# A change to a kernel

A Trainium2 kernel in raw Bass. Each change is traced through the code before it is run; then its result is given, and at the end why.

## The inputs

From the reference program:

~~~python
kernel_name = 'mk_macaron_d2_jaxref_r8_f7df9a'
~~~

The reference program's inputs, by name, type and shape:

~~~text
L0_attn_x: float32 [2, 1024, 256]
L0_attn_ln1_g: float32 [256]
L0_attn_ln1_b: float32 [256]
L0_attn_ln2_g: float32 [256]
L0_attn_ln2_b: float32 [256]
L0_attn_tm_decay: float32 [256]
L0_attn_tm_first: float32 [256]
L0_attn_tm_mk: float32 [1, 1, 256]
L0_attn_tm_mv: float32 [1, 1, 256]
L0_attn_tm_mr: float32 [1, 1, 256]
L0_attn_Wk: float32 [256, 256]
L0_attn_Wv: float32 [256, 256]
L0_attn_Wr: float32 [256, 256]
L0_attn_Wo: float32 [256, 256]
L0_attn_cm_mk: float32 [1, 1, 256]
L0_attn_cm_mr: float32 [1, 1, 256]
L0_attn_Wkey: float32 [1024, 256]
L0_attn_Wval: float32 [256, 1024]
L0_attn_Wcr: float32 [256, 256]
L0_ffn_gate_w: float32 [256, 8]
L0_ffn_w_gate: float32 [8, 256, 176]
L0_ffn_w_up: float32 [8, 256, 176]
L0_ffn_w_down: float32 [8, 176, 256]
L0_ffn_sw_gate: float32 [256, 352]
L0_ffn_sw_up: float32 [256, 352]
L0_ffn_sw_down: float32 [352, 256]
L1_attn_W_in: float32 [768, 256]
L1_attn_b_in: float32 [768]
L1_attn_W_out: float32 [256, 256]
L1_attn_b_out: float32 [256]
L1_ffn_gate_w: float32 [256, 32]
L1_ffn_wg: float32 [32, 256, 96]
L1_ffn_wu: float32 [32, 256, 96]
L1_ffn_wd: float32 [32, 96, 256]
L1_ffn_sg: float32 [256, 192]
L1_ffn_su: float32 [256, 192]
L1_ffn_sd: float32 [192, 256]
~~~

## The kernel

This version passes the check below. Parts that the changes do not touch are left out, as marked.

~~~python
import math
from contextlib import ExitStack
import concourse.bass as bass
from concourse import mybir
F32 = mybir.dt.float32
F32R = mybir.dt.float32r
I32 = mybir.dt.int32
ACT = mybir.ActivationFunctionType
ALU = mybir.AluOpType
AX = mybir.AxisListType
P = 128
D = 256
KD = D // P
BATCH, SEQ = 2, 1024
NTOK = BATCH * SEQ
BT = 512
NB = NTOK // BT
NT = BT // P
TT = NTOK // P
# ... lines 20 to 26 left out
HALVED = (0, 1)
class Layer:
    def __init__(self, experts, top, width, parts):
        self.E, self.K, self.H, self.parts = experts, top, width, parts
# ... lines 31 to 40 left out
LY = [Layer(8, 2, 176, 2), Layer(32, 6, 96, 1)]
LAYER = [LY[0], LY[0], LY[1], LY[1]]
PAIR0 = [0, LY[0].PAIRS, 2 * LY[0].PAIRS, 2 * LY[0].PAIRS + LY[1].PAIRS]
GATHER0 = [0, NB * LY[0].NG, 2 * NB * LY[0].NG, 2 * NB * LY[0].NG + NB * LY[1].NG]
SH0, SH1 = 3, 2
CW0 = 3 * D
H1 = LY[1].H
# ... lines 48 to 53 left out
SETS = ["k1", "k1p", "k2", "q1", "q1p", "ss", "q2", "rn", "v1", "v2"]
WCOL = {"k1": 0, "k1p": 1, "k2": 2, "q1": 3, "q1p": 4, "q2": 5, "v1": 6, "v2": 7}
TAKEN = {"k1": 1, "k1p": 2, "q1": 3, "q1p": 4, "rn": 5, "v1": 6, "v2": 7}
# ... lines 57 to 59 left out
        self.first, self.last = c == 0, c == n - 1
# ... lines 61 to 88 left out
def program(nc, x_in, w0s, w0e, wsq, wa0, w1, wsh1, win, wout, gate0, gate1, vecs, rope, bcol, brow, ident_in, tri_in, cvec_in, xd, yd, out):
# ... lines 90 to 106 left out
    with ExitStack() as ctx:
# ... lines 108 to 115 left out
        graw = [sb("graw0", [P, KD, 8], F32), sb("graw1", [P, KD, 32], F32)]
# ... lines 117 to 146 left out
        xnt = sb("xnt", [P, TT, D], F32)
# ... lines 148 to 156 left out
        W0E = sb("W0E", [P, LY[0].E, LY[0].EW], F32)
# ... lines 158 to 161 left out
        hid = sb("hid", [P, 2, 2, LY[0].H], F32)
# ... lines 163 to 170 left out
        hi_end = wh_at + 4 * LY[0].E * LY[0].EW
        W0H = sb("W0H", [P, LY[0].E, LY[0].EW], F32R, wh_at)
        W0L = sb("W0L", [P, LY[0].E, LY[0].EW], F32R, r1_at)
# ... lines 174 to 177 left out
        SR = sb("SR", [P, 2, NT, D], F32, tb_at)
# ... lines 179 to 209 left out
        assert halves_at >= wsq_at and halves_at >= w_at + 2 * 4 * 4 * LY[1].EW
# ... lines 211 to 216 left out
        WE = inside("WE", [P, LY[1].E * LY[1].EW], F32)
# ... lines 218 to 220 left out
        X2 = [sb(f"X2_{b}", [P, KD, BT], F32, (ring_at, tb_at)[b // 2] + b % 2 * KD * BT * 4) for b in range(NB)]
# ... lines 222 to 249 left out
        assert upto[0] <= tb_at
        XH[3, 0] = ring
        XH[3, 2] = sb("XH3_2", [P, 2, KD, BT], F32R, qt_at - 2 * KD * BT * 4)
# ... lines 253 to 259 stand in the diff
        def norm_bank(n):
            return A_BANK if n + 3 >= NB else B_BANK
        def freed(f, q):
            return max(q - 1, PAIR0[f]) if twofold(f, q) else q
        def up_bank(f, q):
# ... lines 265 to 271 stand in the diff
        def halves(ch):
            if ch.kind == "s0":
                at = lambda part, a, n: W0S[:, (2 * ch.c + part) * CW0 + a:(2 * ch.c + part) * CW0 + a + n]
# ... lines 275 to 302 left out
        class NormSems:
            def __init__(self, name, parts=("hi", "lo")):
                self.var, self.inv, self.scale = sem(name + "_var"), sem(name + "_inv"), sem(name + "_scale")
                self.rows, self.turned = sem(name + "_rows"), sem(name + "_turned")
                if "hi" in parts:
                    self.hi = sem(name + "_hi")
                if "lo" in parts:
                    self.lo = sem(name + "_lo")
        F_NORM = [NormSems(f"nf{f}") for f in range(4)]
        T1_NORM, T2_NORM, AT_NORM = NormSems("nt1", ()), NormSems("nt2"), NormSems("nat", ("hi",))
        class RouteSems:
            def __init__(self):
                self.logits = sem("rt_logits")
                self.zed = sem("rt_zed")
                self.score = sem("rt_score")
                self.mask = sem("rt_mask")
                self.ranked = sem("rt_ranked")
                self.slots = sem("rt_slots")
# ... lines 321 to 324 left out
        class ChunkSems:
            def __init__(self):
# ... lines 327 to 329 left out
                self.hi = sem("ck_hi")
# ... lines 331 to 333 left out
        class TileSems:
            def __init__(self):
# ... lines 336 to 341 left out
                self.hturned = sem("tl_hturned")
# ... lines 343 to 395 left out
        RT, CK, TL, A0, A1 = RouteSems(), ChunkSems(), TileSems(), Mix0Sems(), AttnSems()
# ... lines 397 to 408 left out
        def _(sp):
# ... lines 410 to 421 left out
            rows, left = NTOK, LY[0].ROWS
            while left:
                n = min(rows, left)
                sp.dma_start(xd[0][LY[0].ROWS - left:LY[0].ROWS - left + n], x_in[0:n]).then_inc(filled, 16)
                left -= n
            sp.dma_start(W0E[:], w0e).then_inc(w0e_in, 16)
            sp.dma_start(WSQ[:, 0:4 * SQW], wsq[:, 0:4 * SQW]).then_inc(wsq_in, 16)
# ... lines 429 to 435 stand in the diff
                    sp.dma_start(pairs_of(yd[f // 2])[q - q0][:, 0:m], yo[:, q % Y_RING, 0:m]).then_inc(TL.sent[q % Y_RING], 16)
                sp.wait_ge(scattered[f], 16 * NB * ly.NG)
                for i in range(ly.PAIRS):
# ... lines 439 to 443 left out
                    if between:
                        between(i)
                    if i >= behind:
                        send(q - behind)
                for q in range(q1 - behind, q1):
# ... lines 449 to 456 left out
            for r in range(LY[1].ROWS // NTOK):
# ... lines 458 to 468 left out
            def expert_group(g):
                n = 4 * LY[1].EW
# ... lines 471 to 486 left out
            for t in range(TT):
                sp.wait_ge(g_used, GATHER0[3] + (t + 1) * LY[1].K)
# ... lines 489 to 491 left out
        def _(pool):
# ... lines 493 to 510 left out
            def scatter_tile(f, t):
                ly = LAYER[f]
                b = t // NT
                if t == 0 and f % 2 == 0:
                    pool.wait_ge(filled, 16 * sum(-(-LY[l].ROWS // NTOK) for l in range(f // 2 + 1)))
                if t % NT == 0:
                    pool.wait_ge(RT.slots, NB * f + b + 1)
                    pool.wait_ge(F_NORM[f].rows, NT * (b + 1))
                for k in range(ly.K):
                    nc.gpsimd.indirect_dma_start(xd[f // 2][:, :], bass.IndirectOffsetOnAxis(ap=slot_of[:, t, k:k + 1], axis=0),
                                                 xnt[:, t, :], None).then_inc(scattered[f], 16)
# ... lines 522 to 543 left out
            def expert_low(l, e):
                pool.wait_ge(ew_hi, LY[0].E * l + e + 1)
                nc.gpsimd.tensor_tensor(W0L[:, e, :], W0E[:, e, :], W0H[:, e, :].bitcast(F32), ALU.subtract).then_inc(ew_lo, 1)
            for e in range(LY[0].E):
                expert_low(0, e)
# ... lines 549 to 565 left out
            for s in range(1, STAGES):
# ... lines 567 to 591 left out
                        channel_weights(h)
                if b1 + 1 < NB:
                    inverse_lead(b1 + 1)
                if 0 <= r < NB:
# ... lines 596 to 606 stand in the diff
                    inverse(F_NORM[2], t // NT)
            scatter_tile(2, 0)
            gather(1, 10)
            scatter_tile(2, 1)
# ... lines 611 to 626 left out
        def _(pe):
            mm = nc.tensor.matmul
            def turn(norm, b, src, bank):
                pe.wait_ge(norm.rows, NT * (b + 1))
                for k in range(KD):
                    for a in range(NT):
                        last = nc.tensor.transpose(ps[:, bank + k, a * P:(a + 1) * P], src[:, b * NT + a, k * P:(k + 1) * P], ident[:, :])
                last.then_inc(norm.turned, 1)
            def logits(f, b, bank):
                ly = LAYER[f]
                pe.wait_ge(F_NORM[f].lo, b + 1)
                for a in range(NT):
                    terms = [(x, g, k) for x, g in ((0, 0), (0, 1), (1, 0)) for k in range(KD)]
                    for i, (x, g, k) in enumerate(terms):
                        last = mm(ps[:, bank, a * ly.E:(a + 1) * ly.E], XH[f, b][:, x, k, a * P:(a + 1) * P], gsplit[f // 2][:, g, k, :],
                                  start=(i == 0), stop=(i == len(terms) - 1))
                last.then_inc(RT.logits, 1)
            def rank(f, b, bank):
                E = LAYER[f].E
                pe.wait_ge(RT.mask, NB * f + b + 1)
                now, nxt = prefix[b % 2], prefix[(b + 1) % 2]
                ranks = ps[:, bank, 0:NT * E].rearrange("p (t e) -> p t e", t=NT)
                mm(ranks, tri[:, :], mask[:, :, 0:E], start=True, stop=False)
                mm(ranks, ones, now[:, :, 0:E], start=False, stop=True)
                half = lambda n: half_page[:, :].broadcast_to([P, n])
                upto = ps[:, bank, NT * E:(2 * NT - 1) * E].rearrange("p (t e) -> p t e", t=NT - 1)
                mm(upto, ones, now[:, 1:NT, 0:E], start=True, stop=False)
                mm(ps[:, bank, NT * E:(2 * NT - 1) * E], ones, half((NT - 1) * E), start=False, stop=True)
                mm(ps[:, bank, (2 * NT - 1) * E:2 * NT * E], ones, nxt[:, 0, 0:E], start=True, stop=False)
                mm(ps[:, bank, (2 * NT - 1) * E:2 * NT * E], ones, half(E), start=False, stop=True).then_inc(RT.ranked, 1)
            def expert_row(f, bank):
                pe.wait_ge(RT.ecol, f + 1)
                mm(ps[0:1, bank, 0:P], ecol[:, 13:14], ident[:, :], start=True, stop=True).then_inc(RT.erow, 1)
            def gate_up(ch, ahead):
# ... lines 661 to 670 left out
                for old in ahead:
# ... lines 672 to 675 left out
                gate, up, _ = halves(ch)
                for u, w in enumerate((gate, up)):
# ... lines 678 to 680 left out
                    for i, (l, r) in enumerate(terms):
                        last = mm(ps[0:ch.H, ch.bank + u, :], l, r, start=(i == 0), stop=(i == len(terms) - 1))
                last.then_inc(CK.gu, 1)
            def down(ch):
                if ch.first:
                    pe.wait_ge(CK.sum, ch.group)
                    for h in range(2):
                        mm(ps[:, YB + h, :], one[64:P, 0:1].broadcast_to([64, P]), tri[64:P, 0:64].unsqueeze(1).broadcast_to([64, 8, 64]), start=True, stop=False)
                pe.wait_ge(CK.lo, ch.i + 1)
                w = halves(ch)[2]
                for a in range(NT):
                    for i, (ph, pw) in enumerate(((0, 0), (0, 1), (1, 0))):
                        last = mm(ps[:, YB + a // 2, (a % 2) * D:(a % 2 + 1) * D], HL_of[ch.kind][0:ch.H, ph, ch.i % 2, a * P:(a + 1) * P], w[pw],
# ... lines 694 to 716 left out
            def tiles(f, beside=None, ahead=None, between=None):
                ly = LAYER[f]
                q0, q1 = PAIR0[f], PAIR0[f] + ly.PAIRS
# ... lines 720 to 723 left out
                def turned(q):
                    pe.wait_ge(TL.landed[q % X_RING], 16 * (q // X_RING + 1))
                    pe.wait_ge(TL.xT, q)
                    if f in HALVED:
# ... lines 728 to 733 left out
                def hturned(q):
                    pe.wait_ge(TL.hid, q + 1)
                    pe.wait_ge(TL.hT, q)
                    if f in HALVED:
                        pe.wait_ge(TL.hlo, q)
                    for a in range(ly.tiles_in(q - q0)):
                        for c in range(ly.parts):
                            n = a * ly.parts + c
                            last = nc.tensor.transpose(ps[0:ly.part, hth, n * P:(n + 1) * P],
                                                       hid[:, q % 2, a, c * ly.part:(c + 1) * ly.part], ident[:, :])
                    last.then_inc(TL.hturned, 1)
                def up(q):
                    i = q - q0
                    if i == 0:
                        if f < 2:
                            pe.wait_ge(ew_lo, ly.E * (f + 1))
                        else:
                            pe.wait_ge(w1_in, 16 * 8)
                    if i % 2 == 0:
                        next_experts(f, q)
                    pe.wait_ge(TL.xT, q + 1)
                    pe.wait_ge(TL.hid, freed(f, q))
                    bank = up_bank(f, q)
                    if f in HALVED:
                        pe.wait_ge(TL.xlo, q + 1)
                        for a in range(ly.tiles_in(i)):
                            for k in range(KD):
                                at = bass.ds(expert[2 * q + a] + k * 2 * ly.H, 2 * ly.H)
                                dst = ps[:, bank + a, 0:2 * ly.H]
                                mm(dst, xTh[:, q % 2, a, k, :], flat_hi[:, at], start=(k == 0), stop=False)
                                mm(dst, xTh[:, q % 2, a, k, :], flat_lo[:, at], start=False, stop=False)
                                last = mm(dst, xTl[f][:, q % 2, a, k, :], flat_hi[:, at], start=False, stop=(k == KD - 1))
                        last.then_inc(TL.gu, 1)
                        return
                    for a in range(ly.tiles_in(i)):
                        for k in range(KD):
                            dst = ps[:, bank, a * 2 * ly.H:(a + 1) * 2 * ly.H]
                            last = mm(dst, xT[:, q % 2, a, k, :], flat[:, bass.ds(expert[2 * q + a] + k * 2 * ly.H, 2 * ly.H)],
                                      start=(k == 0), stop=(k == KD - 1))
# ... lines 773 to 779 stand in the diff
                        for a in range(ly.tiles_in(q - q0)):
                            for c in range(ly.parts):
                                at = bass.ds(expert[2 * q + a] + ly.down_at + c * D, D)
                                dst, n = ps[:, ty, a * D:(a + 1) * D], a * ly.parts + c
                                mm(dst, hTh[0:ly.part, q % 2, n, :], flat_hi[0:ly.part, at], start=(c == 0), stop=False)
                                mm(dst, hTh[0:ly.part, q % 2, n, :], flat_lo[0:ly.part, at], start=False, stop=False)
                                last = mm(dst, hTl[f][q % 2][0:ly.part, n, :], flat_hi[0:ly.part, at], start=False, stop=(c == ly.parts - 1))
                        last.then_inc(TL.down, 1)
                        return
                    for a in range(ly.tiles_in(q - q0)):
                        for c in range(ly.parts):
                            last = mm(ps[:, ty, a * D:(a + 1) * D], hT[0:ly.part, q % 2, a * ly.parts + c, :],
                                      flat[0:ly.part, bass.ds(expert[2 * q + a] + ly.down_at + c * D, D)],
                                      start=(c == 0), stop=(c == ly.parts - 1))
                    last.then_inc(TL.down, 1)
                pe.wait_ge(RT.emap, f + 1)
                turned(q0)
# ... lines 797 to 823 stand in the diff
                def turned(b):
                    if b:
                        pe.wait_ge(F_NORM[0].hi, b)
                    turn(F_NORM[0], b, xnt, B_BANK)
                def first_logits(b):
                    pe.wait_ge(F_NORM[0].hi, b + 1)
                    if b:
                        pe.wait_ge(RT.zed, b)
                    E = LY[0].E
                    x = XP[b]
                    for a in range(NT):
                        for k in range(KD):
                            last = mm(ps[:, A_BANK, a * E:(a + 1) * E], x[:, k, a * P:(a + 1) * P], graw[0][:, k, :], start=(k == 0), stop=(k == KD - 1))
                    last.then_inc(RT.logits, 1)
                def ranked(b):
                    if b:
                        pe.wait_ge(RT.slots, b)
                    rank(0, b, A_BANK + 1)
                def chunk(k):
                    if k == 2:
                        pe.wait_ge(F_NORM[0].hi, NB)
# ... lines 845 to 866 left out
                        expert_row(0, A_BANK)
                for ch in chunks[-2:]:
                    down(ch)
# ... lines 870 to 887 stand in the diff
            def route_between(i):
                if i in (13, 17):
                    route_logits(i // 4 - 3)
                if i in (14, 18):
                    route_rank(i // 4 - 3)
            def prepare2():
# ... lines 894 to 903 left out
                pe.wait_ge(RT.slots, NB * 2 + NB)
                expert_row(2, A_BANK)
            def project(b, i, src, done, ready):
                pe.wait_ge(ready, b + 1)
                for m in range(KD):
                    for k in range(KD):
                        last = mm(ps[:, A_BANK + m, :], square(i, k, m * P, P), src[:, k, :], start=(k == 0), stop=(k == KD - 1))
                last.then_inc(done, 1)
            def to_rows(b, i, src, done, ready, bank):
                pe.wait_ge(ready, b + 1)
                for a in range(NT):
                    for k in range(KD):
                        last = mm(ps[:, bank + a // 2, (a % 2) * D:(a % 2 + 1) * D], src[:, k, a * P:(a + 1) * P], square(i, k, 0, D),
                                  start=(k == 0), stop=(k == KD - 1))
                last.then_inc(done, 1)
            def lead_in(i):
                if i == 15:
                    pe.wait_ge(wsq_in, 16)
                    turn(T1_NORM, 0, xnt, A_BANK)
# ... lines 923 to 932 left out
            def mixing():
# ... lines 934 to 937 left out
                def lagging(lag):
                    while len(stream) > lag:
                        down(stream.pop(0))
                for s in range(1, STAGES):
# ... lines 942 to 944 left out
                    for j in range(max(8, len(chunks))):
                        if j < len(chunks):
                            step(chunks[j])
                        if j == 0 and t1:
                            pe.wait_ge(A0.xa, b1)
                            turn(T1_NORM, b1, xnt, A_BANK)
                        if j == 1 and t2:
                            if b2 > 0:
                                pe.wait_ge(A0.sr, b2)
                            turn(T2_NORM, b2, xnt, B_BANK)
# ... lines 955 to 960 left out
                        if j == 5 and nn:
# ... lines 962 to 965 left out
                            else:
                                pe.wait_ge(A0.xa, NB)
                                if n > 1:
                                    pe.wait_ge(RT.score, NB + n)
                            turn(F_NORM[1], n, xnt, norm_bank(n))
                        if j == 5 and rr:
# ... lines 972 to 974 left out
                            rank(1, r, B_BANK + 1)
# ... lines 976 to 982 left out
                        if j == 7 and t2:
# ... lines 984 to 987 left out
                            if rr:
                                pe.wait_ge(RT.slots, NB + r + 1)
                            pe.wait_ge(wsq_in, 32)
                            to_rows(b2, WCR, M[2], A0.psr, A0.crm, B_BANK)
                        lagging(LAG)
                for d, ch in enumerate(DRAIN):
                    if d == SH0 + 1:
                        pe.wait_ge(RT.slots, NB + NB - 1)
                        pe.wait_ge(A0.sr, NB)
                    step(ch)
                    if d == 1:
                        pe.wait_ge(RT.slots, NB + NB - 2)
                        pe.wait_ge(A0.sr, NB)
                        rank(1, NB - 2, B_BANK + 1)
                    if d == 3:
                        turn(F_NORM[1], NB - 1, xnt, A_BANK)
                    if d == 4:
                        logits(1, NB - 1, A_BANK)
                    if d == 7:
                        rank(1, NB - 1, A_BANK + 1)
                    lagging(LAG)
                lagging(0)
            def attend(s, n0, n1):
                for n in range(n0, n1):
# ... lines 1012 to 1020 left out
                    if name == "ss":
                        pe.wait_ge(A1.squares, g + 1)
                        for a in range(NT):
                            for k in range(KD):
                                last = mm(ps[:, bank, a:a + 1], SQ[:, k, a * P:(a + 1) * P], one[:, 0:1].bitcast(F32), start=(k == 0), stop=(k == KD - 1))
                    elif name == "rn":
                        pe.wait_ge(A1.rn, g + 1)
                        for a in range(NT):
                            last = mm(ps[:, bank, a * P:(a + 1) * P], RN[:, a:a + 1].broadcast_to([P, P]), ident[:, :], start=True, stop=True)
                    else:
                        if name == "k1":
                            pe.wait_ge(AT_NORM.hi, g + 1)
                            pe.wait_ge(att_in, 16 * 6)
                        w = WCOL[name] * P
                        for k in range(KD):
                            last = mm(ps[:, bank, :], WIN[:, k, w:w + P], XF[:, j, k, :], start=(k == 0), stop=(k == KD - 1))
                    last.then_inc(A1.made, 1)
            def project_out(s):
# ... lines 1039 to 1041 left out
                for h in range(ST // 2):
                    for i in range(2):
                        a = ((2 * h + i) % NT) * P
                        dst = ps[:, h, i * D:(i + 1) * D]
                        for k in range(KD):
                            last = mm(dst, QT[:, h // 2, k, a:a + P], WSH[:, k, :], start=(k == 0), stop=(k == KD - 1))
                    last.then_inc(A1.y, 1)
            def logits_of(b):
                pe.wait_ge(F_NORM[3].hi, b + 1)
                E = LY[1].E
                if b:
                    pe.wait_ge(RT.score, NB * 3 + b)
                for a in range(NT):
                    for k in range(KD):
                        last = mm(ps[:, A_BANK + 1, a * E:(a + 1) * E], X32[:, k, a * P:(a + 1) * P], graw[1][:, k, :], start=(k == 0), stop=(k == KD - 1))
                last.then_inc(RT.logits, 1)
            def next_turn(b):
                if b:
                    pe.wait_ge(F_NORM[3].lo, b)
                turn(F_NORM[3], b, xnt, B_BANK)
            def next_rank(b):
                if b:
                    pe.wait_ge(RT.slots, NB * 3 + b)
                rank(3, b, A_BANK)
            def first_turns(i):
                if i == 44:
                    turn(AT_NORM, 0, xnt, B_BANK)
                if i == 55:
                    pe.wait_ge(AT_NORM.hi, 1)
                    turn(AT_NORM, 1, xnt, B_BANK)
            def window():
                n = len(SETS)
                attend(0, 0, 2 * n)
                pe.wait_ge(AT_NORM.hi, 2)
                turn(AT_NORM, 2, xnt, B_BANK)
                project_out(0)
                pe.wait_ge(AT_NORM.hi, 3)
# ... lines 1079 to 1088 left out
                turn(AT_NORM, 3, xnt, B_BANK)
# ... lines 1090 to 1093 left out
                pe.wait_ge(AT_NORM.hi, 4)
# ... lines 1095 to 1101 left out
                pe.wait_ge(RT.slots, NB * 3 + NB)
# ... lines 1103 to 1111 left out
            pe.wait_ge(RT.slots, NB + NB)
# ... lines 1113 to 1123 left out
        def _(act):
            fn = nc.scalar.activation
            def std(norm, b):
                act.wait_ge(norm.var, b + 1)
                fn(rs[:, 3, tiles_of(b)], rs[:, 0, tiles_of(b)], ACT.Sqrt).then_inc(norm.inv, 1)
            def rows(norm, b, src):
                act.wait_ge(norm.scale, b + 1)
                for a in range(NT):
                    t = b * NT + a
                    fn(xnt[:, t, :], src[:, a, :], ACT.Identity, bias=rs[:, 2, t:t + 1], scale=rs[:, 1, t:t + 1]).then_inc(norm.rows, 1)
            def high(f, b, bank):
                act.wait_ge(F_NORM[f].turned, b + 1)
                fn(XH[f, b][:, 0], ps[:, bank:bank + 2, :], ACT.Copy).then_inc(F_NORM[f].hi, 1)
            def score(f, b, bank):
                E = LAYER[f].E
                if f < 2:
                    act.wait_ge(RT.zed, NB * f + b + 1)
                    fn(sc[:, tiles_of(b), 0:E], sc[:, tiles_of(b), 0:E], ACT.Exp).then_inc(RT.score, 1)
                else:
                    act.wait_ge(RT.logits, NB * f + b + 1)
                    fn(sc[:, tiles_of(b), 0:E], ps[:, bank, 0:NT * E].rearrange("p (t e) -> p t e", t=NT), ACT.Sigmoid).then_inc(RT.score, 1)
            def silu(ch):
# ... lines 1146 to 1148 left out
                fn(S_of[ch.kind][0:ch.H, ch.i % 2, :], ps[0:ch.H, ch.bank, :], ACT.Silu).then_inc(CK.silu, 1)
            def hidden(ch):
# ... lines 1151 to 1156 left out
                fn(HL_of[ch.kind][0:ch.H, 0, ch.i % 2, :], S_of[ch.kind][0:ch.H, ch.i % 2, :], ACT.Copy).then_inc(CK.hi, 1)
# ... lines 1158 to 1164 left out
            def expert_high(l, e):
                if e == 0:
                    act.wait_ge(w0e_in, 16 * (l + 1))
                    if l == 1:
                        act.wait_ge(CK.down, RUN["c", NB - 1][0][-1].i + 1)
                if l == 0 and e == 6:
                    act.wait_ge(CK.gu, RUN["s", 0, 0][0][-1].i + 1)
                fn(W0H[:, e, :], W0E[:, e, :], ACT.Copy).then_inc(ew_hi, 1)
            def first_prepare():
# ... lines 1174 to 1176 left out
                def plain(b):
                    act.wait_ge(F_NORM[0].turned, b + 1)
                    fn(XP[b][:, :, :], ps[:, B_BANK:B_BANK + 2, :], ACT.Copy).then_inc(F_NORM[0].hi, 1)
                def split_high(b):
                    act.wait_ge(F_NORM[0].hi, b + 1)
                    fn(XH[0, b][:, 0], XP[b][:, :, :], ACT.Copy).then_inc(x_split, 1)
# ... lines 1183 to 1190 left out
                score(0, 0, A_BANK)
# ... lines 1192 to 1194 left out
                score(0, 1, A_BANK)
                plain(2)
                silu(chunks[0])
                score(0, 2, A_BANK)
# ... lines 1199 to 1201 left out
                score(0, 3, A_BANK)
                for k in range(1, len(chunks)):
# ... lines 1204 to 1208 left out
                    if 3 <= k < 3 + LY[0].E:
                        expert_high(0, k - 3)
                hidden(chunks[-1])
            def routed_rows(b):
# ... lines 1213 to 1219 stand in the diff
                    act.wait_ge(CK.gu, RUN["s", 2, b - 2][0][-1].i + 1)
                fn(XH[2, b][:, 0], X2[b][:, :, :], ACT.Copy).then_inc(x_split, 1)
            def route_between(i):
                if i in (13, 17):
                    route_plain(i // 4 - 3)
            def route_beside(i):
# ... lines 1226 to 1237 stand in the diff
                route_split(0)
                shared(2, 0)
                route_split(1)
# ... lines 1241 to 1247 stand in the diff
                route_split(3)
                shared(2, 3)
            def tiles(f, beside=None, between=None):
                ly = LAYER[f]
                q0, q1 = PAIR0[f], PAIR0[f] + ly.PAIRS
                hth = THT if f < 2 else 2
                def turned(q):
# ... lines 1255 to 1258 left out
                    rows_at = xTh if f in HALVED else xT
                    fn(rows_at[:, q % 2, 0:m].rearrange("p a k t -> p (a k t)"), ps[:, TX, 0:m * D], ACT.Copy).then_inc(TL.xT, 1)
                def hturned(q):
                    act.wait_ge(TL.hturned, q + 1)
                    if q >= 2:
                        act.wait_ge(TL.down, q - 1)
                    n_h = ly.tiles_in(q - q0) * ly.parts * P
                    rows_at = hTh if f in HALVED else hT
                    fn(rows_at[0:ly.part, q % 2].rearrange("p a t -> p (a t)")[:, 0:n_h], ps[0:ly.part, hth, 0:n_h], ACT.Copy).then_inc(TL.hT, 1)
                def finished(q):
                    act.wait_ge(TL.down, q + 1)
                    if q >= Y_RING:
                        act.wait_ge(TL.sent[q % Y_RING], 16 * (q // Y_RING))
                    m = ly.tiles_in(q - q0)
                    fn(yo[:, q % Y_RING, 0:m].rearrange("p a d -> p (a d)"), ps[:, down_bank(f, q), 0:m * D], ACT.Copy).then_inc(TL.y, 1)
                def gate(q):
                    act.wait_ge(TL.gu, q + 1)
                    if q >= 2:
                        act.wait_ge(TL.hturned, q - 1)
                    m = ly.tiles_in(q - q0)
                    bank = up_bank(f, q)
                    if f < 2:
                        src = ps[:, bank:bank + m, 0:ly.H]
                    else:
                        src = ps[:, bank, 0:2 * m * ly.H].rearrange("p (a u h) -> p a u h", a=m, u=2)[:, :, 0, :]
                    fn(hid[:, q % 2, 0:m, 0:ly.H], src, ACT.Silu).then_inc(TL.silu, 1)
                turned(q0)
# ... lines 1286 to 1307 stand in the diff
                if b >= 2:
                    act.wait_ge(A0.xx, b - 1)
                for a in range(first, end):
                    t = b * NT + a
                    fn(XA[:, b % 2, a, :], XT[:, t, :], ACT.Identity, bias=lead[:, 4, a:a + 1], scale=lead[:, 2, a:a + 1])
                    fn(xnt[:, t, :], XT[:, t, :], ACT.Identity, bias=lead[:, 5, a:a + 1], scale=lead[:, 3, a:a + 1]).then_inc(T1_NORM.rows, 1)
            def affine(norm, b, which, gain, shift, bank, free, done):
                if b:
                    act.wait_ge(free, b)
                if b % 2:
                    fn(Hb[which][:, :, 0:1], Hb[which][:, :, BT:BT + 1], ACT.Copy).then_inc(A0.edge[which], 1)
                else:
                    fn(Hb[which][:, :, 0:1], zeros[:, :].unsqueeze(2), ACT.Copy).then_inc(A0.edge[which], 1)
                act.wait_ge(norm.turned, b + 1)
                act.wait_ge(A0.edge[which], b + 1)
                for k in range(KD):
                    last = fn(Hb[which][:, k, 1:BT + 1], ps[:, bank + k, :], ACT.Identity, bias=col(shift, k), scale=col(gain, k))
                last.then_inc(done, 1)
            def first_values(b1):
# ... lines 1327 to 1330 left out
                for k in range(KD):
                    last = fn(kw[:, k, :], ps[:, A_BANK + k, :], ACT.Identity, bias=col("tm_first", k))
                last.then_inc(A0.kw, 1)
            def powers(b1):
                act.wait_ge(A0.pr, b1 + 1)
                fn(SG[:, :, :], ps[:, A_BANK:A_BANK + 2, :], ACT.Tanh, scale=0.5).then_inc(A0.sg, 1)
                act.wait_ge(A0.narg, b1 + 1)
                kw, tm = (KW, Tm) if b1 else (KW0, Tm0)
                fn(kw[:, :, :], tm[:, :, :], ACT.Exp, scale=-1.0)
                fn(tm[:, :, :], tm[:, :, :], ACT.Exp).then_inc(A0.ex, 1)
# ... lines 1341 to 1350 left out
            def mixing():
                stream = []
                sent_upto(act, PAIR0[1])
                for s in range(1, STAGES):
# ... lines 1355 to 1357 left out
                    for j in range(max(8, len(chunks))):
# ... lines 1359 to 1366 left out
                        if j == 0 and 0 <= b2 - 1 < NB:
# ... lines 1368 to 1370 left out
                            fn(SR[:, (b2 - 1) % 2].rearrange("p a d -> p (a d)"), ps[:, B_BANK:B_BANK + 2, :].rearrange("p a n -> p (a n)"),
                               ACT.Tanh, scale=0.5).then_inc(A0.sr, 1)
                        if j == 1 and rr:
                            score(1, r, norm_bank(r))
                        if j == 1 and t1:
                            affine(T1_NORM, b1, 0, "ln1_g", "ln1_b", A_BANK, A0.mv, A0.aff1)
                        if j == 2 and t2:
                            affine(T2_NORM, b2, 1, "ln2_g", "ln2_b", B_BANK, A0.crm, A0.aff2)
# ... lines 1379 to 1384 left out
                        if j == 5 and t2:
# ... lines 1386 to 1388 left out
                            fn(OPC[b2 % 2][:, 0], M[2][:, :, :], ACT.Copy).then_inc(T2_NORM.hi, 1)
# ... lines 1390 to 1393 left out
                for d, ch in enumerate(DRAIN):
# ... lines 1395 to 1397 left out
                    if d == 0:
                        score(1, NB - 2, A_BANK)
                    if d == 2:
                        rows(F_NORM[1], NB - 1, XT[:, tiles_of(NB - 1), :])
                    if d == 3:
# ... lines 1403 to 1410 stand in the diff
                act.wait_ge(AT_NORM.turned, b + 1)
                if b >= 2:
                    A1.ready(act, b - 2, "v2")
                fn(XF[:, b % 2], ps[:, bank:bank + 2, :], ACT.Copy).then_inc(AT_NORM.hi, 1)
            def first_turns(i):
                if i == 40:
                    rows(AT_NORM, 0, XT[:, tiles_of(0), :])
                if i == 46:
                    flipped(0, B_BANK)
                if i == 52:
                    rows(AT_NORM, 1, XT[:, tiles_of(1), :])
                if i == 57:
                    flipped(1, B_BANK)
            def keys(g):
# ... lines 1425 to 1429 left out
                fn(KB[:, g % 2, 1, :], ps[:, bank("k2"), :], ACT.Identity, bias=col("k2")).then_inc(A1.k2, 1)
                act.wait_ge(A1.k2, g + 1)
                act.wait_ge(A1.krot, g + 1)
                fn(SQ[:, :, :], KB[:, g % 2], ACT.Square).then_inc(A1.squares, 1)
# ... lines 1434 to 1438 left out
                fn(RN[:, :], ps[:, bank("ss"), 0:NT], ACT.Sqrt).then_inc(A1.std, 1)
                A1.ready(act, g, "q2")
                fn(QT[:, g % 2, 1, :], ps[:, bank("q2"), :], ACT.Identity, bias=col("q2")).then_inc(A1.q2, 1)
            def plain(b):
# ... lines 1443 to 1445 left out
                fn(X32[:, :, :], ps[:, B_BANK:B_BANK + 2, :], ACT.Copy).then_inc(F_NORM[3].hi, 1)
            def split_high(b):
                fn(XH[3, b][:, 0], ps[:, B_BANK:B_BANK + 2, :], ACT.Copy).then_inc(RT.zed, 1)
# ... lines 1449 to 1451 left out
            def window():
# ... lines 1453 to 1455 left out
                flipped(2, B_BANK)
# ... lines 1457 to 1462 left out
                score(3, 0, A_BANK + 1)
# ... lines 1464 to 1468 left out
                score(3, 1, A_BANK + 1)
                flipped(3, B_BANK)
# ... lines 1471 to 1477 left out
                score(3, 2, A_BANK + 1)
                plain(3)
                split_high(3)
                score(3, 3, A_BANK + 1)
# ... lines 1482 to 1494 left out
        def _(dve):
# ... lines 1496 to 1540 left out
            def low(f, b, bank):
                dve.wait_ge(F_NORM[f].hi, b + 1)
# ... lines 1543 to 1550 left out
            def chosen(f, b):
# ... lines 1552 to 1554 left out
                dve.wait_ge(RT.score, NB * f + b + 1)
# ... lines 1556 to 1590 left out
            def slots(f, b, bank):
# ... lines 1592 to 1601 left out
                rank, total = ps[:, bank, 0:n], ps[:, bank, n:2 * n]
# ... lines 1603 to 1612 left out
                st.do(stt(room, old, float(P), rank, ALU.mult, ALU.is_gt))
# ... lines 1614 to 1621 left out
                st.do(tt(vals, by_tile(bs), by_tile(rank), ALU.subtract))
# ... lines 1623 to 1642 left out
                ts(slot_of[:, tiles_of(b), :], v8[:, tiles_of(b), :], -1.0, BIG, ALU.mult, ALU.add).then_inc(RT.slots, 1)
# ... lines 1644 to 1690 left out
            def low_hidden(ch):
                dve.wait_ge(CK.hi, ch.i + 1)
                hl = HL_of[ch.kind]
                tt(hl[0:ch.H, 1, ch.i % 2, :], S_of[ch.kind][0:ch.H, ch.i % 2, :], hl[0:ch.H, 0, ch.i % 2, :].bitcast(F32), ALU.subtract).then_inc(CK.lo, 1)
            def finish(ch):
# ... lines 1696 to 1698 left out
                if ch.kind == "c":
                    gate = SR[:, ch.b % 2].rearrange("p a d -> p (a d)")
                    dve.wait_ge(A0.sr, ch.b + 1)
                    dve.wait_ge(A0.xx, ch.b + 1)
                    st.do(stt(gate, gate, 1.0, sums, ALU.add, ALU.mult))
                    st.sync()
                    stt(rows, gate, 0.5, rows, ALU.mult, ALU.add).then_inc(CK.sum, 1)
# ... lines 1706 to 1724 left out
            def gathered_all(f, first=0, end=None):
                for m in range(first, NB * LAYER[f].NG if end is None else end):
                    gathered(f, m)
# ... lines 1728 to 1734 stand in the diff
                    m = ly.tiles_in(q - q0)
                    bank = up_bank(f, q)
                    if f < 2:
                        src = ps[:, bank:bank + m, ly.H:2 * ly.H]
                    else:
                        src = ps[:, bank, 0:2 * m * ly.H].rearrange("p (a u h) -> p a u h", a=m, u=2)[:, :, 1, :]
                    tt(hid[:, q % 2, 0:m, 0:ly.H], hid[:, q % 2, 0:m, 0:ly.H], src, ALU.mult).then_inc(TL.hid, 1)
# ... lines 1742 to 1754 left out
                def h_low(q):
                    dve.wait_ge(TL.hT, q + 1)
                    if q >= 2:
                        dve.wait_ge(TL.down, q - 1)
                    n = ly.tiles_in(q - q0) * ly.parts
                    flat = lambda v: v[0:ly.part, 0:n, :].rearrange("p a t -> p (a t)")
                    tt(flat(hTl[f][q % 2]), ps[0:ly.part, THT, 0:n * P], flat(hTh[:, q % 2]).bitcast(F32), ALU.subtract).then_inc(TL.hlo, 1)
                if f in HALVED:
                    x_low(q0)
                for q in range(q0, q1):
# ... lines 1765 to 1775 stand in the diff
                        rows(q - lag)
                    if f < 2 and q - q0 < NB:
                        weights(f, q - q0)
# ... lines 1779 to 1789 left out
                if f in HALVED:
                    h_low(q1 - 1)
                else:
                    for q in range(q1 - lag, q1):
                        rows(q)
                return done[0]
            def first_prepare():
# ... lines 1797 to 1820 left out
                slots(0, 0, A_BANK + 1)
# ... lines 1822 to 1825 left out
                slots(0, 1, A_BANK + 1)
# ... lines 1827 to 1831 left out
                slots(0, 2, A_BANK + 1)
# ... lines 1833 to 1835 left out
                slots(0, 3, A_BANK + 1)
# ... lines 1837 to 1845 left out
                    if ch.last:
                        finish(ch)
            def route_stats(b):
# ... lines 1849 to 1855 stand in the diff
            def route_ahead(i):
                if i in (12, 16):
                    offsets(F_NORM[2], i // 4 - 3)
# ... lines 1859 to 1866 left out
            def prepare2(first):
                NG = LY[0].NG
# ... lines 1869 to 1927 left out
            def lead_in(i):
                if i == 11:
                    dve.wait_ge(g_used, GATHER0[0] + LY[0].NG)
# ... lines 1931 to 1935 left out
                if i == 17:
                    dve.wait_ge(g_used, GATHER0[0] + 2 * LY[0].NG)
# ... lines 1938 to 1943 left out
            def lead_out(m):
                last = GATHER0[1] - LY[0].K
# ... lines 1946 to 1950 left out
            def mixing():
                stream, summed = [], []
                def finished(lag):
                    while len(summed) > lag:
                        ch = summed.pop(0)
                        if ch.last:
                            finish(ch)
                for s in range(1, STAGES):
# ... lines 1959 to 1961 left out
                    for j in range(max(8, len(chunks))):
# ... lines 1963 to 1990 left out
                        if j == 6 and rr:
                            slots(1, r, B_BANK + 1)
                        if j == 6 and t2:
                            dve.wait_ge(T2_NORM.hi, b2 + 1)
# ... lines 1995 to 2007 left out
                        finished(LAG)
                for d, ch in enumerate(DRAIN):
# ... lines 2010 to 2013 left out
                    finished(LAG)
# ... lines 2015 to 2019 left out
                    if d == 2:
                        offsets(F_NORM[1], NB - 1)
                        slots(1, NB - 2, B_BANK + 1)
# ... lines 2023 to 2028 left out
                    if d == 8:
                        slots(1, NB - 1, A_BANK + 1)
                for ch in stream:
                    low_hidden(ch)
                finished(0)
                experts(1, A_BANK)
            def residual(b):
                dve.wait_ge(AT_NORM.rows, NT * (b + 1))
                st.do(tt(XT[:, tiles_of(b), :], XT[:, tiles_of(b), :], xnt[:, tiles_of(b), :], ALU.add))
# ... lines 2038 to 2074 left out
            def split_low(b):
                dve.wait_ge(RT.zed, NB * 2 + b + 1)
                tt(XH[3, b][:, 1], ps[:, B_BANK:B_BANK + 2, :], XH[3, b][:, 0].bitcast(F32), ALU.subtract).then_inc(F_NORM[3].lo, 1)
# ... lines 2078 to 2080 left out
            def first_turns(i):
                NG = LY[1].NG
# ... lines 2083 to 2093 left out
            def window(first):
                f = 3
                NG = LY[1].NG
# ... lines 2097 to 2103 left out
                rotated(0, "q1", QT[:, 0, 0, :], A1.qrot)
# ... lines 2105 to 2108 left out
                rotated(1, "q1", QT[:, 1, 0, :], A1.qrot)
# ... lines 2110 to 2127 left out
                rotated(2, "q1", QT[:, 0, 0, :], A1.qrot)
                slots(f, 0, A_BANK)
# ... lines 2130 to 2133 left out
                slots(f, 1, A_BANK)
                rotated(3, "k1", KB[:, 1, 0, :], A1.krot)
                residual(3)
                rotated(3, "q1", QT[:, 1, 0, :], A1.qrot)
# ... lines 2138 to 2147 left out
                for b in (2, 3):
                    split_low(b)
                    chosen(f, b)
                    slots(f, b, A_BANK)
# ... lines 2152 to 2164 left out
            st.do(copy(graw[0][:, :, :], raw0))
            st.do(copy(graw[1][:, :, :], raw1))
            st.sync()
            for l in range(2):
                st.do(copy(gsplit[l][:, 0], graw[l][:, :, :]))
            st.sync()
            for l in range(2):
                st.do(tt(gsplit[l][:, 1], graw[l][:, :, :], gsplit[l][:, 0].bitcast(F32), ALU.subtract))
# ... lines 2173 to 2193 left out
    E, H = ly.E, ly.H
# ... lines 2195 to 2197 left out
def kernel(**inputs):
# ... lines 2199 to 2234 left out
    gate = lambda w: np.ascontiguousarray(by_k(w))
# ... lines 2236 to 2248 left out
~~~

## The check

Each version is built for the chip and then run in the instruction-level simulator with its race detector on. The run must end, and the outputs must be finite and agree with the reference within bounds. A version can fail by a data race, a semaphore race, a deadlock, NaN or inf, wrong values, a read of memory that it has not written, or a refusal by the build. The simulator fills memory that was never written with NaN and refuses most reads of bytes that still belong to an earlier tile. The race detector takes semaphore waits and drains, with what follows from them, as order. Queue order serves between TensorE's matmuls and transposes, except in the row-tile case below; on another engine it does not order a compute instruction's write after an earlier compute instruction's read, whatever the distance. It also counts as data races, when nothing orders them, two engines on one PSUM bank and 32-partition quadrant, reads included; two matmuls from different row tiles of one tiling mode into one bank and quadrant; and two Pool instructions in which different Q7 cores both read or both write the same 16 partitions, the cores being counted from each operand's start partition. A wait on an engine's compute instruction covers its earlier compute instructions. Most reads of SBUF or PSUM bytes last written under another tensor's name are refused, padding included.

## Change 1, to the kernel above

~~~diff
--- before.py
+++ after.py
@@ -253,7 +253,7 @@
         XH[3, 3] = sb("XH3_3", [P, 2, KD, BT], F32R, qt_at)
         ps = ctx.enter_context(nc.psum_tensor("ps", [P, 8, BT], F32))
         YB, A_BANK, B_BANK = 0, 4, 6
-        ROUTE, TURN2 = 4, 5
+        ROUTE, TURN2 = (5, 5, 4, 4), (4, 4, 5, 5)
         TX, TGU, THT, TY = 0, 1, 3, 7
         def twofold(f, q):
             return f >= 2
@@ -265,7 +265,7 @@
             return A_BANK if twofold(f, q) and q % 2 else TGU
         def down_bank(f, q):
             if f < 2:
-                return TY
+                return (TY, B_BANK)[q % 2]
             return A_BANK + 1 if twofold(f, q) and q % 2 else 3
         S_of = {"s0": S0, "c": S0, "s1": S1}
         HL_of = {"s0": HL0, "c": HL0, "s1": HL1}
@@ -429,7 +429,7 @@
             def tiles(f, between=None):
                 ly = LAYER[f]
                 q0, q1 = PAIR0[f], PAIR0[f] + ly.PAIRS
-                behind = 6 if f < 2 else 7
+                behind = 7
                 def send(q):
                     sp.wait_ge(TL.y, q + 1)
                     m = ly.tiles_in(q - q0)
@@ -596,11 +596,9 @@
                     scatter(1, r)
             inverse(F_NORM[1], NB - 1)
             scatter(1, NB - 2)
-            for e in range(6):
+            for e in range(LY[0].E):
                 expert_low(1, e)
             scatter(1, NB - 1)
-            for e in range(6, LY[0].E):
-                expert_low(1, e)
             for t in range(10):
                 gather(1, t)
                 if t in (3, 7):
@@ -773,7 +771,7 @@
                     last.then_inc(TL.gu, 1)
                 def down_rows(q):
                     pe.wait_ge(TL.hT, q + 1)
-                    pe.wait_ge(TL.y, freed(f, q))
+                    pe.wait_ge(TL.y, max(q - 1, q0))
                     ty = down_bank(f, q)
                     if f in HALVED:
                         pe.wait_ge(TL.hlo, q + 1)
@@ -797,27 +795,19 @@
                 for q in range(q0, q1):
                     if q + 1 < q1:
                         turned(q + 1)
-                    if f < 2:
-                        if q > q0:
-                            hturned(q - 1)
-                        if ahead:
-                            ahead(q - q0)
-                        up(q)
-                        if between:
-                            between(q - q0)
-                        if q > q0:
-                            down_rows(q - 1)
-                    else:
-                        up(q)
-                        if q > q0:
-                            hturned(q - 1)
-                        if q > q0 + 1:
-                            down_rows(q - 2)
+                    if ahead:
+                        ahead(q - q0)
+                    up(q)
+                    if between:
+                        between(q - q0)
+                    if q > q0:
+                        hturned(q - 1)
+                    if q > q0 + 1:
+                        down_rows(q - 2)
                     if beside:
                         beside(q - q0)
                 hturned(q1 - 1)
-                if f >= 2:
-                    down_rows(q1 - 2)
+                down_rows(q1 - 2)
                 down_rows(q1 - 1)
             def first_prepare():
                 chunks = [ch for b in range(NB) for ch in RUN["s", 0, b][0]]
@@ -870,18 +860,20 @@
             def route_turn(b):
                 if b:
                     pe.wait_ge(RT.score, NB * 2 + b)
-                turn(F_NORM[2], b, xnt, TURN2)
+                if b in (1, 2):
+                    pe.wait_ge(RT.slots, NB * 2 + b)
+                turn(F_NORM[2], b, xnt, TURN2[b])
             def route_logits(b):
                 pe.wait_ge(F_NORM[2].hi, b + 1)
                 E = LY[1].E
                 for a in range(NT):
                     for k in range(KD):
-                        last = mm(ps[:, TURN2, a * E:(a + 1) * E], X2[b][:, k, a * P:(a + 1) * P], graw[1][:, k, :], start=(k == 0), stop=(k == KD - 1))
+                        last = mm(ps[:, TURN2[b], a * E:(a + 1) * E], X2[b][:, k, a * P:(a + 1) * P], graw[1][:, k, :], start=(k == 0), stop=(k == KD - 1))
                 last.then_inc(RT.logits, 1)
             def route_rank(b):
                 if b:
                     pe.wait_ge(RT.slots, NB * 2 + b)
-                rank(2, b, ROUTE)
+                rank(2, b, ROUTE[b])
             def route_ahead(i):
                 if i in (13, 17):
                     route_turn(i // 4 - 3)
@@ -1213,7 +1205,7 @@
                 rows(F_NORM[2], b, XT[:, tiles_of(b), :])
             def route_plain(b):
                 act.wait_ge(F_NORM[2].turned, b + 1)
-                fn(X2[b][:, :, :], ps[:, TURN2:TURN2 + 2, :], ACT.Copy).then_inc(F_NORM[2].hi, 1)
+                fn(X2[b][:, :, :], ps[:, TURN2[b]:TURN2[b] + 2, :], ACT.Copy).then_inc(F_NORM[2].hi, 1)
             def route_split(b):
                 act.wait_ge(F_NORM[2].hi, b + 1)
                 if b >= 2:
@@ -1226,12 +1218,12 @@
                 if i in (12, 16):
                     routed_rows(i // 4 - 3)
                 if i in (13, 17):
-                    score(2, i // 4 - 3, TURN2)
+                    score(2, i // 4 - 3, TURN2[i // 4 - 3])
             def prepare2():
                 std(F_NORM[2], 2)
                 routed_rows(2)
                 route_plain(2)
-                score(2, 2, TURN2)
+                score(2, 2, TURN2[2])
                 act.wait_ge(sh1_in, 16 * SH1)
                 for c in range(SH1):
                     fn(WS1[:, 2 * c * EWS:(2 * c + 1) * EWS], stage1[:, c, :], ACT.Copy).then_inc(hi_split, 1)
@@ -1241,7 +1233,7 @@
                 std(F_NORM[2], 3)
                 routed_rows(3)
                 route_plain(3)
-                score(2, 3, TURN2)
+                score(2, 3, TURN2[3])
                 shared(2, 1)
                 route_split(2)
                 shared(2, 2)
@@ -1286,22 +1278,18 @@
                 for q in range(q0, q1):
                     if q + 1 < q1:
                         turned(q + 1)
-                    if f < 2:
-                        if q > q0:
-                            hturned(q - 1)
-                        if between:
-                            between(q - q0)
-                        gate(q)
-                        if q > q0:
-                            finished(q - 1)
-                    else:
-                        gate(q)
-                        if q > q0:
-                            hturned(q - 1)
+                    gate(q)
+                    if q > q0:
+                        hturned(q - 1)
+                    if between:
+                        between(q - q0)
+                    if f in HALVED and q > q0 + 1:
+                        finished(q - 2)
                     if beside:
                         beside(q - q0)
                 hturned(q1 - 1)
                 if f in HALVED:
+                    finished(q1 - 2)
                     finished(q1 - 1)
             def lead_rows(b, first=0, end=NT):
                 act.wait_ge(T1_NORM.scale, b + 1)
@@ -1403,8 +1391,9 @@
                         high(1, NB - 1, A_BANK)
                     if d == 5:
                         score(1, NB - 1, A_BANK)
-                    if 3 <= d < 3 + LY[0].E:
-                        expert_high(1, d - 3)
+                    if 3 <= d < 3 + LY[0].E // 2:
+                        expert_high(1, 2 * (d - 3))
+                        expert_high(1, 2 * (d - 3) + 1)
                 for ch in stream:
                     hidden(ch)
             def flipped(b, bank):
@@ -1728,7 +1717,7 @@
             def tiles(f, per_pair, after, beside=None, ahead=None, between=None):
                 ly = LAYER[f]
                 q0, q1 = PAIR0[f], PAIR0[f] + ly.PAIRS
-                lag = 1 if f < 2 else 2
+                lag = 2
                 done = [0]
                 def gated(q):
                     dve.wait_ge(TL.silu, q + 1)
@@ -1765,11 +1754,11 @@
                     if f in HALVED:
                         if q + 1 < q1:
                             x_low(q + 1)
-                        if q > q0:
-                            h_low(q - 1)
+                    gated(q)
+                    if f in HALVED and q > q0:
+                        h_low(q - 1)
                     if ahead:
                         ahead(q - q0)
-                    gated(q)
                     if between:
                         between(q - q0)
                     if f not in HALVED and q >= q0 + lag:
@@ -1849,7 +1838,7 @@
                 dve.wait_ge(g_used, GATHER0[1] + (b + 1) * LY[0].NG)
                 stats(F_NORM[2], b, XT[:, tiles_of(b), :])
             def route_slots(b):
-                slots(2, b, ROUTE)
+                slots(2, b, ROUTE[b])
             def route_low(b):
                 dve.wait_ge(x_split, NB + b + 1)
                 tt(XH[2, b][:, 1], X2[b][:, :, :], XH[2, b][:, 0].bitcast(F32), ALU.subtract).then_inc(F_NORM[2].lo, 1)
~~~

### Trace

1. Hunks in order.
 - Constants: `ROUTE, TURN2` become per-batch tuples. Rank banks are 5,5,4,4, and turn/logit banks start at 4,4,5,5.
 - `down_bank`: for f<2 it alternates bank 7 (even q) and bank 6 (odd q).
 - SP `tiles`: `behind = 7` for every f.
 - Pool: all eight `expert_low(1, e)` now come before `scatter(1, NB - 1)`.
 - PE `down_rows`: waits `TL.y >= max(q - 1, q0)`.
 - PE loop: one order for every f, namely turned(q+1), ahead, up(q), between, hturned(q-1), down_rows(q-2). The tail is adjusted.
 - PE `route_turn`/`route_logits`/`route_rank`: indexed banks, plus a wait on `RT.slots` for b in (1, 2).
 - ACT `route_plain` and `score(2, ...)`: indexed banks.
 - ACT loop: turned(q+1), gate(q), hturned(q-1), between, finished(q-2), beside. The tail finishes two pairs.
 - ACT drain: two `expert_high(1, ...)` per step, d = 3..6.
 - DVE: `lag = 2`; gated(q) now precedes h_low(q-1) and ahead. `route_slots` takes its indexed bank.

2. Down banks. Does down_rows(q) overwrite a bank that ACT still reads? The previous pair of the same parity is q-2, and `TL.y >= q-1` means finished(0..q-2) are done. For q0 and q0+1 the threshold is q0, so everything from the earlier f is finished. ACT finished(q-2) is the TL.y producer for f in HALVED, and it runs in its iteration q, where PE issues down_rows(q-2). For the last two pairs, PE issues down_rows(q1-2) and down_rows(q1-1), matched by ACT finished(q1-2) and finished(q1-1). The wait closes this.

3. Routing banks. For b=0, turn fills 4 and 5, logits go to 4 and rank to 5. Before logits, `pe.wait_ge(F_NORM[2].hi, b + 1)` covers ACT's read of 4 and 5. For b=1, turn refills 4 and 5: `RT.score` covers the read of 4 and the new `RT.slots >= 2*NB + 1` covers the DVE read of rank bank 5. For b=2, turn takes 5 and 6: `RT.slots >= 2*NB + 2` frees 5. Bank 6 was read by ACT finished for odd pairs, and `norm.rows >= 12` comes from ACT `routed_rows(2)` in prepare2, whose earlier instructions that wait covers if prepare2 follows tiles(1) (the call order is left out). Rank 2 goes to 4, whose last reader was score(1), already waited on. For b=3, the banks are protected by score(2), hi and slots(2). No bank conflict appears here.

4. Hidden-row ring. gate(q) writes hid[q%2] after `TL.hturned >= q-1`, meaning PE hturned(q-2), issued in PE iteration q-1. up(q) waits `TL.hid >= q`, produced by DVE gated(q-1). hturned(q-1) on PE waits `TL.hid >= q`, `TL.hT >= q-1` and `TL.hlo >= q-1`. These come from gated(q-1), ACT hturned(q-2) and DVE h_low(q-2), all in iteration q-1 of their engines. With no callbacks, the three queues advance: iteration 1 is up(1), gate(1), gated(1), PE hturned(0), ACT hturned(0), h_low(0). Iteration 2 adds down_rows(0), whose `TL.hT >= 1` and `TL.hlo >= 1` were met in iteration 1. The basic pipeline closes.

5. Sends. SP send(q-7) waits for finished(q-7), which is issued in ACT iteration q-5. The next load is then for q+1, which PE needs in its iteration q, so there is slack of several iterations. The ring sizes are left out, but a later `behind` demands a y that is produced earlier relative to the load. No cycle is shown.

6. Callbacks in tiles(1). Does each callback sit in a compatible place on both PE and ACT? On PE `route_between` is:
 `if i in (13, 17): route_logits(i // 4 - 3)`
 and `route_logits(b)` begins `pe.wait_ge(F_NORM[2].hi, b + 1)`. On ACT `route_between` is `if i in (13, 17): route_plain(i // 4 - 3)`, and `route_plain` ends `.then_inc(F_NORM[2].hi, 1)`. The names match the `between` parameters of the two `tiles` functions; the calls themselves are in left-out lines.

7. The old order at i=13, q=q0+13. PE: hturned(q-1), route_turn(0), up(q), route_logits(0). ACT: hturned(q-1), route_plain(0), gate(q). PE's hturned(q-1) came before its wait for hi, so ACT could pass hturned(q-1) and reach route_plain(0). No cycle.

8. The new order at i=13. Feeding first: ACT routed_rows(0) is in `route_beside(12)` and waits norm.scale, which follows DVE `offsets` in `route_ahead(12)`. DVE reaches that after gated(12) and h_low(11), both fed by ACT gate(12) and hturned(11), which precede beside(12). So rows arrive and PE route_turn(0) in `ahead(13)` runs, raising F_NORM[2].turned to 1. PE then runs up(q) and TL.gu becomes q+1.
 - PE next issues between(13): route_logits(0), waiting `F_NORM[2].hi >= 1`.
 - ACT iteration 13: turned(q+1) is fed by PE turned(q+1), already issued. gate(q) needs `TL.gu >= q+1` (met) and `TL.hturned >= q-1` (met by PE hturned(q-2) in iteration 12).
 - ACT then issues hturned(q-1): `act.wait_ge(TL.hturned, q + 1)` with argument q-1 demands `TL.hturned >= q`.
 - TL.hturned has one increment per PE hturned. PE has issued hturned up to q-2, so the value is q-1. The increment to q comes from PE hturned(q-1), which stands after `between(q - q0)` in the new PE loop.
 - PE is therefore held at hi until ACT route_plain(0), and ACT is held at TL.hturned until PE hturned(q-1).

9. Can anything else break the cycle? Another producer of F_NORM[2].hi for batch 0 would be needed, or another increment of TL.hturned. The printed increments are `route_plain` and PE `hturned` alone, and a surplus increment would have broken the passing counts. Queues execute in program order: the Trainium skill's PSUM page describes ScalarE's queue as strict FIFO, and its TensorE page says only LDWEIGHTS is pulled ahead while MATMULs stay in program order. So neither engine can skip its wait. DVE does not help: gated(q) finishes and h_low(q-1) waits for TL.hT, which ACT has not raised.

10. tiles(0) beforehand. `lead_in` at i=15 turns T1_NORM into bank 4/5, away from 6/7, so the new down bank does not meet it; the rest of lead_in is left out. Its i<13 path shows no such pairing.

11. Drain and Pool order. expert_low(1, 6) and expert_low(1, 7) need expert_high up to ACT d=6, and score(1, NB-1) comes at d=5, so `scatter(1, NB - 1)` loses nothing in liveness. Whether the earlier W0H/W0L writes for e=6, 7 overlap data still being read depends on address lines that are left out; no verdict rests on it.

12. Weighing. The bank moves and ring waits hold. The moved callbacks do not: with route_logits ahead of hturned(q-1) on PE and route_plain behind hturned(q-1) on ACT, the thirteenth pair of tiles(1) closes a two-engine cycle on every schedule. The possible overlap in step 11 is only possible. The forecast is a hang.

Verdict before the run: it deadlocks (chance of passing: 4 in 100).

### Result

The version deadlocked.

~~~text
DeadlockException: Deadlock detected!
simulate(): machine quiescent with 37 timeline(s) still parked — deadlock:
  Core 0: PE waits for ACT, ACT waits for PE.
  Core 0: PE is stuck at I-8509 (Matmult, kernel.py:871): nf2_hi (Sem156) is 0 and must be >= 1. ACT I-18376 (Activation, kernel.py:1208) would add 1, but comes 2 instructions after I-18373, where ACT is stuck; 3 more instructions would add to it.
  Core 0: ACT is stuck at I-18373 (EventSemaphore, just before kernel.py:1259): tl_hturned (Sem206) is 32 and must be >= 33. PE I-8523 (Matmult, kernel.py:740) would add 1, but comes 12 in
~~~

## Trying a fix

Step 8 found this fault. `nf2_hi`, 0 against 1, is PE's `route_logits(0)` wait; `tl_hturned`, 32 against 33, is ACT's `hturned(q - 1)` wait, so q = 33. The repair lets PE issue that transpose before `between`, restoring the old relative order.

~~~diff
--- before.py
+++ after.py
@@ -799,8 +799,8 @@
                         ahead(q - q0)
                     up(q)
+                    if q > q0:
+                        hturned(q - 1)
                     if between:
                         between(q - q0)
-                    if q > q0:
-                        hturned(q - 1)
                     if q > q0 + 1:
                         down_rows(q - 2)
~~~

`hturned(32)` on PE needs only work from the other engines' previous iteration, so ACT passes its wait and reaches `route_plain(0)`. `route_rank` at 14 and 18 also follows the transpose, which frees DVE's `h_low`. No count or space changes. The remaining risks are the left-out DVE callback positions and a bank or semaphore race in the later routing batches, which the deadlock could have hidden; the printed waits seem to cover them. Chance of passing: 80 in 100.

The patched version passed the check.

The run confirms that PE's `hturned(q - 1)` ahead of `between` removes the deadlock, and that the left-out DVE callback positions and the later routing batches, on which the forecast leaned, pass too; the patched version was not run on a chip. The patch cures the fault. It gives up only the placing of `between` directly after `up(q)`, and keeps `down_rows(q - 2)` behind it. The change's other hunks were tested only together.

## Why change 1 failed

The rule comes from the code: a `wait_ge` in one in-order queue must not stand before the work that the other engine needs in order to reach the increment waited for. In the kernel before the change, for `f < 2`, PE issued `hturned(q - 1)` before `ahead`, `up` and `between`.

A chip would hang too (not run): the waits are real, the Trainium skill's PSUM page gives ScalarE strict FIFO, and its page on debugging hangs names unsatisfiable waits as a cause.

The trace in hindsight. The forecast was right, by the real cause. Step 8 decided it, and it holds. Step 12 is false at "the thirteenth pair of tiles(1)": i = 13 counts from 0, so it is the fourteenth pair.

Steps 5, 10 and 11 rested partly on left-out lines, and step 3 on a left-out call order. The patched version keeps the changed banks, sends and Pool order and passes, so these raise no objection in the check; step 11's possible W0H/W0L overlap, also kept there, is settled only for the simulator.

To carry over. When a software-pipelined loop is reordered on several engines, place each callback on every engine relative to the stages around it and check, at the trips where the callback acts, that no wait in it stands before an increment that the producer's engine must itself wait for before it reaches the producer.
